# Earlier softmax-shift computation in the graph attention Vector loop, and a new split of the GELU hinge terms among Scalar, Vector and Tensor engines in the feed-forward phase

A Trainium2 kernel in raw Bass, reviewed for correctness before it was run.

## The reference

~~~python
import numpy as np
import jax
import jax.numpy as jnp
def _softmax(x, axis=-1):
    return jax.nn.softmax(x, axis=axis)
def _gelu(x):
    return jax.nn.gelu(x, approximate=True)
def _silu(x):
    return jax.nn.silu(x)
def _sigmoid(x):
    return jax.nn.sigmoid(x)
def _layernorm(x, axis=-1, eps=1e-05):
    m = jnp.mean(x, axis=axis, keepdims=True)
    v = jnp.var(x, axis=axis, keepdims=True)
    return (x - m) / jnp.sqrt(v + eps)
def _scatter_add(tgt, idx, src, axis=0):
    return tgt.at[idx].add(src)
def _segment_sum(src, seg, n):
    return jax.ops.segment_sum(src, seg, n)
kernel_name = 'mk_gps_d1_gnn_r8_04746c'
def setup_inputs(seed: int=0):
    np.random.seed(seed)
    _w = jnp.asarray
    def _rec_inputs():
        import jax
        import jax.numpy as jnp
        _gk = jax.random.key(seed)
        x = -0.0002117 + 1 * jax.random.normal(jax.random.fold_in(_gk, 1), (3125, 1024), jnp.float32)
        src = jax.random.randint(jax.random.fold_in(_gk, 2), (50000,), 0, 3125, jnp.int32)
        dst = jnp.minimum((3125 * jax.random.uniform(jax.random.fold_in(_gk, 3), (50000,)) ** 2.0).astype(jnp.int32), 24999)
        _o = jnp.argsort(dst, stable=True)
        src = src[_o]
        dst = dst[_o]
        return (x, src, dst)
    x, src, dst = _rec_inputs()
    def _L0_gnn_setup():
        import jax, jax.numpy as jnp
        import numpy as np
        N = 3125
        E = 50000
        H = 4
        C = 256
        D_IN = 1024
        NEG_SLOPE = 0.2
        key = jax.random.key(seed)
        k1, k2, k3, k4, k5, k6 = jax.random.split(key, 6)
        x = jax.random.normal(k1, (N, D_IN), dtype=jnp.float32)
        edge_index = jax.random.randint(k2, (2, E), 0, N, dtype=jnp.int64)
        scale = 1.0 / np.sqrt(D_IN)
        W = jax.random.normal(k3, (D_IN, H * C), dtype=jnp.float32) * scale
        att_src = jax.random.normal(k4, (H, C), dtype=jnp.float32) * 0.1
        att_dst = jax.random.normal(k5, (H, C), dtype=jnp.float32) * 0.1
        bias = jax.random.normal(k6, (H * C,), dtype=jnp.float32) * 0.01
        return {'x': x, 'edge_index': edge_index, 'W': W, 'att_src': att_src, 'att_dst': att_dst, 'bias': bias}
    _L0_gnn_all = _L0_gnn_setup()
    _L0_gnn_in = {k: v for k, v in _L0_gnn_all.items() if k in ('W', 'att_src', 'att_dst', 'bias')}
    del _L0_gnn_all
    def _L0_mix_setup():
        import jax, jax.numpy as jnp
        import numpy as np
        DIM = 1024
        NUM_HEADS = 16
        HEAD_DIM = DIM // NUM_HEADS
        key = jax.random.key(seed)
        ks = jax.random.split(key, 9)
        s = 1.0 / np.sqrt(DIM)
        x = jax.random.normal(ks[0], (8, 512, DIM), dtype=jnp.float32)
        Wq = jax.random.uniform(ks[1], (DIM, DIM), jnp.float32, -s, s)
        bq = jax.random.uniform(ks[2], (DIM,), jnp.float32, -s, s)
        Wk = jax.random.uniform(ks[3], (DIM, DIM), jnp.float32, -s, s)
        bk = jax.random.uniform(ks[4], (DIM,), jnp.float32, -s, s)
        Wv = jax.random.uniform(ks[5], (DIM, DIM), jnp.float32, -s, s)
        bv = jax.random.uniform(ks[6], (DIM,), jnp.float32, -s, s)
        Wo = jax.random.uniform(ks[7], (DIM, DIM), jnp.float32, -s, s)
        bo = jax.random.uniform(ks[8], (DIM,), jnp.float32, -s, s)
        return {'x': x, 'Wq': Wq, 'bq': bq, 'Wk': Wk, 'bk': bk, 'Wv': Wv, 'bv': bv, 'Wo': Wo, 'bo': bo}
    _L0_mix_all = _L0_mix_setup()
    _L0_mix_in = {k: v for k, v in _L0_mix_all.items() if k in ('Wq', 'bq', 'Wk', 'bk', 'Wv', 'bv', 'Wo', 'bo')}
    del _L0_mix_all
    def _L0_ffn_setup():
        import jax, jax.numpy as jnp
        import numpy as np
        MANT_BITS = 8
        _PWL_X = jnp.linspace(-4.0, 4.0, 33, dtype=jnp.float32)
        _PWL_Y = 0.5 * _PWL_X * (1.0 + jax.lax.erf(_PWL_X / jnp.sqrt(jnp.float32(2.0))))
        def float2fix(x, mantissa_bits):
            s = jnp.float32(2.0 ** mantissa_bits)
            q = jnp.round(x * s) / s
            return x + jax.lax.stop_gradient(q - x)
        def pwlin_gelu_basic(x, mantissa_bits_in, mantissa_bits_out):
            xq = float2fix(x, mantissa_bits_in)
            y = jnp.interp(xq, _PWL_X, _PWL_Y)
            y = jnp.where(xq > 4.0, xq, jnp.where(xq < -4.0, jnp.float32(0.0), y))
            return float2fix(y, mantissa_bits_out)
        key = jax.random.key(seed)
        k_x, k_w1, k_b1, k_w2, k_b2 = jax.random.split(key, 5)
        dim, ff_dim = (1024, 512)
        B, S = (32, 512)
        sc1 = 1.0 / np.sqrt(dim)
        sc2 = 1.0 / np.sqrt(ff_dim)
        return {'x': jax.random.normal(k_x, (B, S, dim), dtype=jnp.float32), 'w1': jax.random.uniform(k_w1, (dim, ff_dim), jnp.float32, -sc1, sc1), 'b1': jax.random.uniform(k_b1, (ff_dim,), jnp.float32, -sc1, sc1), 'w2': jax.random.uniform(k_w2, (ff_dim, dim), jnp.float32, -sc2, sc2), 'b2': jax.random.uniform(k_b2, (dim,), jnp.float32, -sc2, sc2)}
    _L0_ffn_all = _L0_ffn_setup()
    _L0_ffn_in = {k: v for k, v in _L0_ffn_all.items() if k in ('w1', 'b1', 'w2', 'b2')}
    del _L0_ffn_all
    return {'x': x, 'src': src, 'dst': dst, 'L0_gnn_W': _L0_gnn_in['W'], 'L0_gnn_att_src': _L0_gnn_in['att_src'], 'L0_gnn_att_dst': _L0_gnn_in['att_dst'], 'L0_gnn_bias': _L0_gnn_in['bias'], 'L0_mix_Wq': _L0_mix_in['Wq'], 'L0_mix_bq': _L0_mix_in['bq'], 'L0_mix_Wk': _L0_mix_in['Wk'], 'L0_mix_bk': _L0_mix_in['bk'], 'L0_mix_Wv': _L0_mix_in['Wv'], 'L0_mix_bv': _L0_mix_in['bv'], 'L0_mix_Wo': _L0_mix_in['Wo'], 'L0_mix_bo': _L0_mix_in['bo'], 'L0_ffn_w1': _L0_ffn_in['w1'], 'L0_ffn_b1': _L0_ffn_in['b1'], 'L0_ffn_w2': _L0_ffn_in['w2'], 'L0_ffn_b2': _L0_ffn_in['b2']}
def reference(x, src, dst, L0_gnn_W, L0_gnn_att_src, L0_gnn_att_dst, L0_gnn_bias, L0_mix_Wq, L0_mix_bq, L0_mix_Wk, L0_mix_bk, L0_mix_Wv, L0_mix_bv, L0_mix_Wo, L0_mix_bo, L0_ffn_w1, L0_ffn_b1, L0_ffn_w2, L0_ffn_b2):
    import jax
    import jax.numpy as jnp
    def _L0_gnn_ref(x, edge_index, W, att_src, att_dst, bias):
        import jax, jax.numpy as jnp
        import numpy as np
        N = 3125
        E = 50000
        H = 4
        C = 256
        D_IN = 1024
        NEG_SLOPE = 0.2
        xp = (x @ W).reshape(N, H, C)
        a_src = jnp.einsum('nhc,hc->nh', xp, att_src)
        a_dst = jnp.einsum('nhc,hc->nh', xp, att_dst)
        loops = jnp.arange(N, dtype=edge_index.dtype)
        src = jnp.concatenate([edge_index[0], loops])
        dst = jnp.concatenate([edge_index[1], loops])
        e = jax.nn.leaky_relu(a_src[src] + a_dst[dst], NEG_SLOPE)
        m = jax.ops.segment_max(e, dst, num_segments=N)
        ee = jnp.exp(e - m[dst])
        z = jax.ops.segment_sum(ee, dst, num_segments=N)
        alpha = ee / z[dst]
        msgs = xp[src] * alpha[:, :, None]
        out = jax.ops.segment_sum(msgs, dst, num_segments=N)
        out = out.reshape(N, H * C) + bias
        return jax.nn.relu(out)
    def _L0_mix_ref(x, Wq, bq, Wk, bk, Wv, bv, Wo, bo):
        import jax, jax.numpy as jnp
        import numpy as np
        DIM = 1024
        NUM_HEADS = 16
        HEAD_DIM = DIM // NUM_HEADS
        B, P, D = x.shape
        H, Hd = (NUM_HEADS, HEAD_DIM)
        Q = (x @ Wq.T + bq).reshape(B, P, H, Hd)
        K = (x @ Wk.T + bk).reshape(B, P, H, Hd)
        V = (x @ Wv.T + bv).reshape(B, P, H, Hd)
        Q = jax.nn.elu(Q) + 1.0
        K = jax.nn.elu(K) + 1.0
        KV = jnp.einsum('bphd,bphe->bhde', K, V)
        out = jnp.einsum('bphd,bhde->bphe', Q, KV)
        Z = jnp.einsum('bphd,bhd->bph', Q, K.sum(axis=1))
        out = out / (Z[..., None] + 1e-06)
        out = out.reshape(B, P, D)
        return out @ Wo.T + bo
    def _L0_ffn_ref(x, w1, b1, w2, b2):
        import jax, jax.numpy as jnp
        import numpy as np
        MANT_BITS = 8
        _PWL_X = jnp.linspace(-4.0, 4.0, 33, dtype=jnp.float32)
        _PWL_Y = 0.5 * _PWL_X * (1.0 + jax.lax.erf(_PWL_X / jnp.sqrt(jnp.float32(2.0))))
        def float2fix(x, mantissa_bits):
            s = jnp.float32(2.0 ** mantissa_bits)
            q = jnp.round(x * s) / s
            return x + jax.lax.stop_gradient(q - x)
        def pwlin_gelu_basic(x, mantissa_bits_in, mantissa_bits_out):
            xq = float2fix(x, mantissa_bits_in)
            y = jnp.interp(xq, _PWL_X, _PWL_Y)
            y = jnp.where(xq > 4.0, xq, jnp.where(xq < -4.0, jnp.float32(0.0), y))
            return float2fix(y, mantissa_bits_out)
        h = jnp.einsum('bsd,df->bsf', x, w1) + b1
        h = float2fix(h, MANT_BITS)
        h = pwlin_gelu_basic(h, MANT_BITS, MANT_BITS)
        h = float2fix(h, MANT_BITS)
        out = jnp.einsum('bsf,fd->bsd', h, w2) + b2
        return float2fix(out, MANT_BITS)
    edge_index = jnp.stack([src, dst])
    xn = _layernorm(x, axis=-1)
    x = x + _L0_gnn_ref(xn, edge_index, L0_gnn_W, L0_gnn_att_src, L0_gnn_att_dst, L0_gnn_bias) + _L0_mix_ref(xn[None], L0_mix_Wq, L0_mix_bq, L0_mix_Wk, L0_mix_bk, L0_mix_Wv, L0_mix_bv, L0_mix_Wo, L0_mix_bo)[0]
    x = x + _L0_ffn_ref(_layernorm(x, axis=-1)[None], L0_ffn_w1, L0_ffn_b1, L0_ffn_w2, L0_ffn_b2)[0]
    return x
_drawn_inputs = setup_inputs
def setup_inputs(seed=0):
    import zlib
    import numpy as np
    out = dict(_drawn_inputs(seed))
    spreads = {}
    factors = {'L0_gnn_bias': 7.922,
     'L0_mix_Wq': 8.0,
     'L0_mix_bq': 64.0,
     'L0_mix_Wk': 8.0,
     'L0_mix_bk': 64.0,
     'L0_mix_Wv': 8.0,
     'L0_mix_bv': 5.475,
     'L0_mix_Wo': 5.191,
     'L0_mix_bo': 3.415,
     'L0_ffn_b1': 8.0}
    for name, (base, spread) in spreads.items():
        noise = np.random.default_rng([zlib.crc32(name.encode()), seed]).standard_normal(out[name].shape)
        drawn = base * np.exp(spread * noise) if base else spread * noise
        out[name] = jnp.asarray(drawn.astype(out[name].dtype))
    for name, factor in factors.items():
        out[name] = (out[name] * factor).astype(out[name].dtype)
    return out
~~~

## The kernel before

This version passed the check below.

Parts that the change does not touch are left out, as marked.

~~~python
import math
import concourse.bass as bass
from concourse import mybir
from contextlib import ExitStack
F32 = mybir.dt.float32
F32R = mybir.dt.float32r
BF16 = mybir.dt.bfloat16
I32 = mybir.dt.int32
U32 = mybir.dt.uint32
ALU = mybir.AluOpType
ACT = mybir.ActivationFunctionType
AX = mybir.AxisListType
N = 3125
D = 1024
E = 50000
H, C = 4, 256
MH, MD = 16, 64
F = 512
T = 125
NT = N // T
KB = D // 128
FB = F // 128
CH = 125
NCH = E // CH
PAIR = 2
CPT1, CPT2 = 6, 10
FULL = 112
CB = 4
CR = NCH // CB
ZW, ZN = 1527, 50
CNT = 128 * ZW * ZN
UW = 625
UB = UW // T
UC = N // UW
UN = H * UC
SLOPE = 0.2
LN_EPS = 1e-5
NEWTON = 4
LN_STEPS = 7 + 2 * NEWTON
Z_EPS = 1e-6
NEVER = -3.0e38
ROUND = 1.5 * 2.0 ** 15
KNOTS = [0.25 * i for i in range(17)]
EVEN = [0.5 * x * math.erf(x / math.sqrt(2.0)) for x in KNOTS]
KINKS = [4.0 * (EVEN[i + 1] - EVEN[i]) - (4.0 * (EVEN[i] - EVEN[i - 1]) if i else 0.0) for i in range(16)]
# ... lines 46 to 55 left out
def gps_layer(nc, x, src, dst, gnn_w, att_src, att_dst, gnn_bias, wq, bq, wk, bk, wv, bv, wo, bo,
              w1, b1, w2, b2, out):
    counts = nc.dram_tensor("counts", (CNT,), F32).ap()
# ... lines 59 to 62 left out
    keys_dram = nc.dram_tensor("edge_keys", (E,), F32).ap()
    xnT_dram = nc.dram_tensor("xnT", (NT * 128, KB * T), F32).ap()
    base_dram = nc.dram_tensor("base", (N, D), F32).ap()
    gat_dram = nc.dram_tensor("gat", (N, D), F32).ap()
    asrc_dram = nc.dram_tensor("asrc", (H * N,), F32).ap()
    outer = ExitStack()
    with outer:
        def keep(name, shape, dt=F32):
            return outer.enter_context(nc.sbuf_tensor(name, shape, dt))
# ... lines 72 to 74 left out
        with ExitStack() as first:
            edges = Edges(nc, first)
            kv_sum = first.enter_context(nc.sbuf_tensor("kv_sum", [MD, MH, MD], F32))
            k_sum = first.enter_context(nc.sbuf_tensor("k_sum", [T, D], F32))
# ... lines 79 to 82 left out
        with ExitStack() as second:
            values_whole = second.enter_context(nc.sbuf_tensor("values", [128, NT, D], F32))
# ... lines 85 to 91 left out
def allocators(nc, st, tag):
    def sb(name, shape, dt=F32):
        return st.enter_context(nc.sbuf_tensor(f"{tag}_{name}", shape, dt))
    def ps(name, shape):
        return st.enter_context(nc.psum_tensor(f"{tag}_{name}", shape, F32))
    def sem(name):
        return st.enter_context(nc.semaphore(f"{tag}_{name}"))
# ... lines 99 to 162 left out
def project(nc, psum, xT, w, done, halves=(0, 1), before=None):
    for half in halves:
        cols = slice(half * 512, (half + 1) * 512)
        last = product(nc, psum[0:T, cols], lambda s, b: xT[:, s, b, 0:T], lambda m, b: w[:, m, b, cols], KB, before)
    last.then_inc(done, 1)
def turn_rows(nc, tr, rows, ident, done):
    for b in range(KB):
        last = nc.tensor.transpose(tr[:, b, 0:T], rows[:, b * 128:(b + 1) * 128], ident[0:T, 0:T])
    last.then_inc(done, 1)
def high(nc, out, source):
    return nc.scalar.activation(out, source, ACT.Copy)
def low(nc, out, source, high_part):
    return nc.vector.tensor_tensor(out, source, high_part.bitcast(F32), ALU.subtract)
class Edges:
    def __init__(self, nc, st):
        def sb(name, shape, dt=F32):
            return st.enter_context(nc.sbuf_tensor(f"E_{name}", shape, dt))
        def sem(name):
            return st.enter_context(nc.semaphore(f"E_{name}"))
# ... lines 182 to 200 left out
    STEPS = staticmethod(lambda cpt: 1 + 2 * cpt + 3)
# ... lines 202 to 244 left out
class SplitWeights:
    def __init__(self, nc, st, tag, todo, ident, raw):
# ... lines 247 to 251 left out
        self.blocks = [(w, place, o) for w, place in todo for o in range(KB)]
    def load(self, sp, which):
        for r in which:
            w, _, o = self.blocks[r]
            if r >= self.ring:
                sp.wait_ge(self.turned, r - self.ring + 1)
            sp.dma_start(self.raw[:, r % self.ring, :], w[o * 128:(o + 1) * 128, :]).then_inc(self.raw_loaded[r % self.ring], 16)
    def turn(self, pe, which):
        for r in which:
            pe.wait_ge(self.raw_loaded[r % self.ring], 16 * (r // self.ring + 1))
            if r >= 2:
                pe.wait_ge(self.low_ready, r - 1)
            for i in range(KB):
                last = self.nc.tensor.transpose(self.tr[:, r % 2, i, :], self.raw[:, r % self.ring, i * 128:(i + 1) * 128], self.ident[:, :])
            last.then_inc(self.turned, 1)
    def highs(self, r):
        return sum(len(place.shape) == 4 for _, place, _ in self.blocks[:r + 1])
    def take_high(self, act, which):
        for r in which:
            _, place, o = self.blocks[r]
            if len(place.shape) == 4:
                act.wait_ge(self.turned, r + 1)
                high(self.nc, place[:, 0, :, o * 128:(o + 1) * 128], self.tr[:, r % 2, :, :]).then_inc(self.high_ready, 1)
    def take_low(self, dve, which):
        for r in which:
            _, place, o = self.blocks[r]
# ... lines 278 to 284 left out
def keys_and_values(nc, st, a):
# ... lines 286 to 294 left out
    with ExitStack() as pst:
# ... lines 296 to 307 left out
        with nc.Block() as block:
            @block.sync
            def _(sp):
# ... lines 311 to 313 left out
                weights.load(sp, blocks)
                sp.wait_ge(weights.turned, len(blocks))
                for tile, row in ((bk_row, a["bk"]), (bv_row, a["bv"])):
                    sp.dma_start(tile[:, :], row.partition_broadcast(T)).then_inc(rows_loaded, 16)
# ... lines 318 to 343 left out
            def _(dve):
# ... lines 345 to 355 left out
                dve.wait_ge(xn_ready, 1)
                dve.wait_ge(weights.low_ready, len(blocks))
            @block.tensor
            def _(pe):
                pe.wait_ge(ident_ready, 1)
                pe.wait_ge(keys_made, 1)
                for b in range(CB):
                    last = nc.tensor.transpose(ktr[0:CH, b, 0:CR], key_c[:, b, :], ident[0:CR, 0:CR])
                last.then_inc(keys_turned, 1)
                weights.turn(pe, blocks)
    xT_whole = sb("xT_whole", [128, KB, T])
# ... lines 367 to 375 left out
    with nc.Block() as block:
# ... lines 377 to 399 left out
        def _(act):
            edges.load(act, a["keys_dram"], 0, CPT1, 0)
            def take(g, slot):
                act.wait_ge(turned, g + 1)
                nc.scalar.activation(xT_whole[:, :, :], tr[:, :, 0:T], ACT.Copy).then_inc(xT_copied, 1)
                act.wait_ge(xT_copied, g + 1)
                high(nc, xT[:, slot, 0, :, :], xT_whole[:, :, :]).then_inc(xT_high, 1)
            take(0, 0)
            def body(g, n):
# ... lines 409 to 418 left out
        def _(dve):
# ... lines 420 to 426 left out
            def body(g, n):
# ... lines 428 to 436 left out
                nc.vector.scalar_tensor_tensor(out=k[:, :], in0=k[:, :], scalar=0.0, in1=ex[:, :],
                                               op0=ALU.max, op1=ALU.add).then_inc(k_ready, 1)
                def values_of(half):
                    cols = slice(half * 512, (half + 1) * 512)
# ... lines 441 to 457 left out
        def _(pe):
            pe.wait_ge(xn_ready, 1)
            turn_rows(nc, tr, rows, ident, turned)
            def body(g, n):
# ... lines 462 to 470 left out
                for h in range(MH):
                    if h % (MH // 2) == 0:
                        pe.wait_ge(v_ready, g * 2 + h // (MH // 2) + 1)
                    cols = slice(h * MD, (h + 1) * MD)
                    m = nc.tensor.matmul(kv[:, h, :], v[:, cols], k[:, cols], start=True, stop=True)
                m.then_inc(kv_done, 1)
            over_tiles(pe, body)
def linear_attention(nc, st, a):
# ... lines 479 to 488 left out
    with ExitStack() as pst:
# ... lines 490 to 499 left out
        with nc.Block() as block:
# ... lines 501 to 518 left out
            def _(dve):
# ... lines 520 to 531 left out
                dve.wait_ge(mixer_low, KB)
            @block.tensor
            def _(pe):
                pe.wait_ge(ones_ready, 1)
                for half in range(2):
                    cols = slice(half * 512, (half + 1) * 512)
                    m = nc.tensor.matmul(mm[0:T, 1, cols], ones[:, :], k_sum[:, cols], start=True, stop=True)
                m.then_inc(ks_done, 1)
                weights.turn(pe, range(KB))
# ... lines 541 to 544 left out
                for j in range(KB):
# ... lines 546 to 548 left out
                    for half in range(2):
                        cols = slice(half * 512, (half + 1) * 512)
                        m = nc.tensor.matmul(mm[:, j % 2, cols], kv_pairs[:, j, :], woT[:, j, cols], start=True, stop=True)
                    m.then_inc(mixed, 1)
    xT, qT = sb("xT", [128, 2, KB, T], F32R), sb("qT", [128, 2, KB, T], F32R)
# ... lines 554 to 563 left out
    ONE = dict(lead=1, step=1, tail=1)
    with nc.Block() as block:
# ... lines 566 to 605 left out
        def _(dve):
# ... lines 607 to 620 left out
            def body(g, n):
# ... lines 622 to 631 left out
                nc.vector.scalar_tensor_tensor(out=q[:, :], in0=q[:, :], scalar=0.0, in1=ex[:, :],
                                               op0=ALU.max, op1=ALU.add).then_inc(q_plus, 1)
                dve.wait_ge(q_plus, g + 1)
                chain.step(nc.vector.tensor_tensor(qk[:, :], q[:, :], ks_row[:, :], ALU.mult))
# ... lines 636 to 651 left out
            finish(NT - 1)
        @block.tensor
        def _(pe):
            def query(g):
# ... lines 656 to 672 left out
def graph_values(nc, st, a):
# ... lines 674 to 689 left out
    HALVES = (slice(0, D // 2), slice(D // 2, D))
    with nc.Block() as block:
# ... lines 692 to 723 left out
        def _(dve):
# ... lines 725 to 733 left out
            def body(g, n):
# ... lines 735 to 738 left out
                for half in range(2):
                    chain.settle()
                    dve.wait_ge(copied, g * 2 + 5 + half)
                    for i, (terms, row) in enumerate(((asrc, as_row), (adst, ad_row))):
                        for h in (2 * half, 2 * half + 1):
                            cols = slice(h * C, (h + 1) * C)
                            last = nc.vector.tensor_tensor_reduce(
                                out=product[:, i * 2 + h % 2, :], in0=v_ps[n % 2][0:T, cols], in1=row[:, cols], scale=1.0,
                                scalar=0.0, op0=ALU.mult, op1=ALU.add, accum_out=terms[:, h:h + 1])
                            if half == 0 or i == 0 or h < H - 1:
                                chain.step(last)
                last.then_inc(summed, 1)
                dve.wait_ge(summed, g + 3)
                chain.step(nc.vector.tensor_copy(asrc_all[:, :, bass.ds(g, 1)], asrc[:, :].unsqueeze(2)))
                chain.step(nc.vector.tensor_copy(adst_all[:, bass.ds(g, 1), :], adst[:, :].unsqueeze(1)))
            over_tiles(dve, body, chain=chain, steps=2 * H - 1 + 2)
            chain.settle()
        @block.tensor
        def _(pe):
            pe.sem_inc(copied, 4)
            pe.sem_inc(summed, 2)
            def body(g, n):
# ... lines 761 to 763 left out
                project(nc, v_ps[n % 2], xT[:, n % 2, :, :, :], w, done,
                        before=None if fixed(g, 1) else lambda b: pe.wait_ge(w_low, b + 1))
            over_tiles(pe, body, lead=1)
def graph_attention(nc, st, a):
# ... lines 768 to 778 left out
    aT = sb("aT", [H * NT, T])
    top_parts, top = sb("top_parts", [T, H, UC]), sb("top", [T, H])
    raised = sb("raised", [T, H])
    bdst = sb("bdst", [T, H])
    shift, low_shift = sb("shift", [T, 2, H]), sb("low_shift", [T, 2, H])
    total_parts = sb("total_parts", [T, 2, H, UC])
    total, inverse = sb("total", [T, H]), sb("inverse", [T, H])
    acc = ps("acc", [128, D])
    tr = ps("tr", [128, 2, 2, 512])
    aps = ps("aps", [128, 512])
    terms_turned, terms_copied, terms_stored = sem("terms_turned"), sem("terms_copied"), sem("terms_stored")
    row_loaded = [sem(f"row_loaded{c}") for c in range(UC)]
    bias_loaded = sem("bias_loaded")
    count_loaded = [sem(f"count_loaded{i}") for i in range(2)]
# ... lines 793 to 796 left out
    gat_free, gat_stored, link, seen = sem("gat_free"), sem("gat_stored"), sem("link"), sem("seen")
    def unit(u, slot):
        return (u % UN) // UC, (u % UC) * UW, (slot + u // UN) % 2
    with nc.Block() as block:
        @block.sync
        def _(sp):
# ... lines 803 to 806 left out
            sp.wait_ge(terms_stored, 16)
            for c in range(UC):
                cols = slice(c * UW, (c + 1) * UW)
                sp.dma_start(asrc_row[:, :, cols], a["asrc_dram"].rearrange("(h n) -> h n", h=H)[:, cols]
# ... lines 811 to 823 left out
        def _(act):
            for c in range(UC):
                act.wait_ge(row_loaded[c], 16)
            act.wait_ge(max_ready, 2)
            def high_branch(u, slot):
                h, s, sl = unit(u, slot)
                nc.scalar.activation(probs[:, u % 4, :], asrc_row[:, h, s:s + UW], ACT.Exp,
                                     bias=shift[:, sl, h:h + 1]).then_inc(high_ready, 1)
            def low_branch(u, slot):
                h, s, sl = unit(u, slot)
                nc.scalar.activation(low[:, u % 2, :], asrc_row[:, h, s:s + UW], ACT.Exp, scale=SLOPE,
                                     bias=low_shift[:, sl, h:h + 1]).then_inc(low_ready, 1)
# ... lines 836 to 840 left out
            def body(g, n):
                slot, last = n % 2, not fixed(g, 0, NT - 2)
                for u in range(UN):
                    more = not last or u + 3 < UN
                    if more:
                        if u + 3 == UN:
                            act.wait_ge(max_ready, g * 2 + 4)
                        act.wait_ge(turned, g * UN + u + 1)
                        high_branch(u + 3, slot)
                    act.wait_ge(turned, g * UN + u + 1)
                    nc.scalar.activation(probsT[:, u % 2, 0:4, :], tr[0:T, u % 2, 0, 0:4 * T].rearrange("p (b t) -> p b t", b=4),
                                         ACT.Copy).then_inc(copied, 1)
                    nc.scalar.activation(probsT[:, u % 2, 4, :], tr[0:T, u % 2, 1, 0:T], ACT.Copy).then_inc(copied, 1)
                    if more:
                        act.wait_ge(joined, g * UN + u + 2)
                        low_branch(u + 3, slot)
            over_tiles(act, body)
        STEPS = UC + H * UC + 4 + 2 * 3
        @block.vector
        def _(dve):
# ... lines 861 to 863 left out
            chain.step(nc.vector.memset(top[:, :], 0.0))
            def absences(slot, c):
                chain.settle()
                chain.step(nc.vector.tensor_scalar(absent[:, :], count[:, slot, c * UW:(c + 1) * UW], 0.0, NEVER,
                                                   ALU.is_equal, ALU.mult))
            def part_of_max(n):
                c, h = n // H, n % H
                chain.step(nc.vector.tensor_tensor_reduce(
                    out=scratch[:, n % 2, :], in0=absent[:, :], in1=asrc_row[:, h, c * UW:(c + 1) * UW],
                    scale=1.0, scalar=NEVER, op0=ALU.add, op1=ALU.max, accum_out=top_parts[:, h, c:c + 1]))
            def maximum(g, slot):
                chain.step(nc.vector.tensor_copy(bdst[:, :].unsqueeze(1), adst_all[:, bass.ds(g, 1), :]))
                chain.settle()
                chain.step(nc.vector.tensor_reduce(top[:, :], top_parts[:, :, :], AX.X, ALU.max))
                chain.settle()
                chain.step(nc.vector.tensor_tensor(raised[:, :], top[:, :], bdst[:, :], ALU.add))
                chain.settle()
                chain.step(nc.vector.scalar_tensor_tensor(out=top[:, :], in0=raised[:, :], scalar=SLOPE, in1=raised[:, :],
                                                          op0=ALU.mult, op1=ALU.max))
                chain.settle()
                nc.vector.tensor_tensor(shift[:, slot, :], bdst[:, :], top[:, :], ALU.subtract).then_inc(max_ready, 1)
                nc.vector.scalar_tensor_tensor(out=low_shift[:, slot, :], in0=bdst[:, :], scalar=SLOPE, in1=top[:, :],
                                               op0=ALU.mult, op1=ALU.subtract).then_inc(max_ready, 1)
            def weigh(u, slot, count_u):
                h, s, sl = unit(u, slot)
                dve.wait_ge(low_ready, count_u)
                nc.vector.tensor_tensor(probs[:, u % 4, :], probs[:, u % 4, :], low[:, u % 2, :], ALU.max).then_inc(joined, 1)
                dve.wait_ge(joined, count_u)
                nc.vector.scalar_tensor_tensor(out=probs[:, u % 4, :], in0=probs[:, u % 4, :], scalar=1.0,
                                               in1=count[:, sl, s:s + UW], op0=ALU.min, op1=ALU.mult,
                                               accum_out=total_parts[:, sl, h, u % UC:u % UC + 1]).then_inc(weighted, 1)
            def finish(half, slot, units):
                hs = slice(2 * half, 2 * half + 2)
                dve.wait_ge(weighted, units)
                chain.step(nc.vector.tensor_reduce(total[:, hs], total_parts[:, slot, hs, :], AX.X, ALU.add))
                chain.settle()
                chain.step(nc.vector.reciprocal(inverse[:, hs], total[:, hs]))
# ... lines 901 to 906 left out
                    if h % 2 == 0:
                        chain.step(ins)
                ins.then_inc(halves_ready, 1)
            dve.wait_ge(count_loaded[0], 32)
            for n in range(H * UC):
                if n % H == 0:
                    absences(0, n // H)
                    dve.wait_ge(row_loaded[n // H], 16)
                if n % 2 == 0:
                    chain.settle()
                    dve.sem_inc(seen, 1)
                part_of_max(n)
            chain.settle()
            maximum(0, 0)
            for u in range(2):
                weigh(u, 0, u + 1)
            dve.wait_ge(bias_loaded, 16)
            ahead_of_tiles(chain)
            def body(g, n):
                slot, last = n % 2, not fixed(g, 0, NT - 2)
                for u in range(UN):
                    spread = not last and 1 <= u <= 3 * UC
                    part, third = (u - 1) // 3, (u - 1) % 3
                    if spread and third == 0:
                        if part == 0:
                            dve.wait_ge(count_loaded[1 - slot], (g + 1 - (1 - slot)) * 16 + 32)
                        absences(1 - slot, part)
                    if not last or u + 2 < UN:
                        weigh(u + 2, slot, g * UN + u + 3)
                    if spread:
                        chain.settle()
                        dve.sem_inc(seen, 1)
                        for h in ((0, 1), (2,), (3,))[third]:
                            part_of_max(part * H + h)
                    if not last and u == 3 * UC + 1:
                        chain.settle()
                        maximum(g + 1, 1 - slot)
                    if u == 0 and fixed(g, 1):
                        finish(1, 1 - slot, g * UN)
                    if u == 11:
                        dve.wait_ge(gat_free, g + 1)
                        finish(0, slot, g * UN + UN // 2)
            over_tiles(dve, body, lead=1, tail=2, chain=chain, steps=STEPS)
            finish(1, (NT - 1) % 2, NT * UN)
        @block.tensor
        def _(pe):
            pe.sem_inc(halves_ready, 2)
            nc.tensor.transpose(aps[0:H * NT, 0:T], asrc_all[:, :, :].rearrange("p h t -> p (h t)"), ident[0:T, 0:T]).then_inc(terms_turned, 1)
            def turn(u, count_u):
                pe.wait_ge(weighted, count_u)
                for b in range(UB):
                    into = tr[0:T, u % 2, b // 4, (b % 4) * T:(b % 4 + 1) * T]
                    m = nc.tensor.transpose(into, probs[:, u % 4, b * T:(b + 1) * T], ident[0:T, 0:T])
                m.then_inc(turned, 1)
            turn(0, 1)
            def body(g, n):
                slot, last = n % 2, not fixed(g, 0, NT - 2)
                for u in range(UN):
                    if not last or u + 1 < UN:
                        turn(u + 1, g * UN + u + 2)
                    h = u // UC
                    if u % (2 * UC) == 0:
                        pe.wait_ge(halves_ready, g * 2 + 1 + u // (2 * UC))
                    pe.wait_ge(copied, g * (2 * UN) + 2 * u + 2)
                    for b in range(UB):
                        t = (u % UC) * UB + b
                        m = nc.tensor.matmul(acc[0:T, h * C:(h + 1) * C], probsT[:, u % 2, b, :], values[:, t, h * C:(h + 1) * C],
                                             start=(t == 0), stop=(t == NT - 1))
                    m.then_inc(multiplied, 1)
            over_tiles(pe, body)
def feed_forward(nc, st, a):
    sb, ps, sem = allocators(nc, st, "F")
    ident = a["ident"]
    w1, w2 = sb("w1", [128, 2, KB, F], F32R), sb("w2", [128, 2, FB, D], F32R)
    b1_row, b2_row = sb("b1_row", [T, F]), sb("b2_row", [T, D])
    KN, PE_TERMS = len(KINKS), 13
    kinks = sb("kinks", [T, 2, KN, T], F32R)
    base_in, gat_in = sb("base_in", [T, D]), sb("gat_in", [T, D])
    RING = 4
    x1 = sb("x1", [T, RING, D])
    xn = sb("xn", [T, D])
    stats, moments, root = sb("stats", [T, 2, 6]), sb("moments", [T, 2]), sb("root", [T, 5])
    xT = sb("xT", [128, 2, KB, T], F32R)
    work = sb("work", [T, 4, F])
    hid, magnitude, halves, gelu = (work[:, i, :] for i in range(4))
    terms = sb("terms", [T, PE_TERMS, F], F32R)
    folded = sb("folded", [T, KN - PE_TERMS, F])
    geluT = sb("geluT", [128, 2, FB, T], F32R)
    fed = sb("fed", [T, D])
    knots = sb("knots", [T, KN])
    tr, hid_ps = ps("tr", [128, KB, 128]), ps("hid_ps", [T, F])
    even_ps, gelu_tr, fed_ps = ps("even_ps", [T, F]), ps("gelu_tr", [128, FB, 128]), ps("fed_ps", [128, D])
    raw1, raw2, kink_row = sb("raw1", [128, KB, F]), sb("raw2", [128, FB, D]), sb("kink_row", [T, KN])
    kinks_whole = work[:, :, :].rearrange("p i f -> p (i f)")[:, 0:KN * T].rearrange("p (i t) -> p i t", i=KN)
    in_loaded, xn_ready, turned, xT_high, xT_low = sem("in_loaded"), sem("xn_ready"), sem("turned"), sem("xT_high"), sem("xT_low")
    hid_done, hid_fixed, size_ready = sem("hid_done"), sem("hid_fixed"), sem("size_ready")
    terms_scalar, terms_vector, even_done = sem("terms_scalar"), sem("terms_vector"), sem("even_done")
    gelu_ready, gelu_turned, gelu_high, gelu_low = sem("gelu_ready"), sem("gelu_turned"), sem("gelu_high"), sem("gelu_low")
    fed_done, fed_free = sem("fed_done"), sem("fed_free")
    fed_fixed, out_ready, out_stored, out_free = sem("fed_fixed"), sem("out_ready"), sem("out_stored"), sem("out_free")
    stats_seen, link = sem("stats_seen"), sem("link")
    w_loaded, biases_loaded = [sem("w1_loaded"), sem("w2_loaded")], sem("biases_loaded")
    w_high, w_low, kinks_ready = [sem("w1_high"), sem("w2_high")], [sem("w1_low"), sem("w2_low")], sem("kinks_ready")
    kinks_made, kinks_high = sem("kinks_made"), sem("kinks_high")
    def parts_of(raw):
        k = raw.shape[1] // 2
        return slice(0, k), slice(k, 2 * k)
    BY_SCALAR = range(1, 13)
    BY_VECTOR = range(13, PE_TERMS)
    FOLDED = range(PE_TERMS, KN)
    TILES = dict(lead=1, step=RING, tail=2)
    with nc.Block() as block:
        @block.sync
        def _(sp):
            sp.sem_inc(out_free, 1)
            def load(g):
                load_rows(sp, base_in, rows_of(a["base_dram"], g), in_loaded)
                load_rows(sp, gat_in, rows_of(a["gat_dram"], g), in_loaded)
            def keep_out(g):
                sp.wait_ge(out_ready, g + 1)
                store_rows(sp, rows_of(a["out"], g), fed, out_stored)
                sp.wait_ge(out_stored, g * 32 + 32)
                sp.sem_inc(out_free, 1)
            load(0)
            for i, (raw, w) in enumerate(((raw1, a["w1"]), (raw2, a["w2"]))):
                sp.dma_start(raw[:, :, :], w.rearrange("(k p) n -> p k n", p=128)).then_inc(w_loaded[i], 16)
            sp.dma_start(b1_row[:, :], a["b1"].partition_broadcast(T)).then_inc(biases_loaded, 16)
            sp.dma_start(b2_row[:, :], a["b2"].partition_broadcast(T)).then_inc(biases_loaded, 16)
            sp.wait_ge(xn_ready, 1)
            load(1)
            sp.wait_ge(xn_ready, 2)
            load(2)
            def body(g, n):
                if fixed(g, 0, NT - 4):
                    sp.wait_ge(xn_ready, g + 3)
                    load(g + 3)
# ... lines 1043 to 1047 left out
        def _(act):
# ... lines 1049 to 1051 left out
            def some_terms(g):
                act.wait_ge(size_ready, g + 1)
                for i in BY_SCALAR:
                    nc.scalar.activation(terms[:, i, :], magnitude[:, :], ACT.Relu, bias=knots[:, i:i + 1]).then_inc(terms_scalar, 1)
            def weights(i, w, raw):
                act.wait_ge(w_loaded[i], 16)
                for part in parts_of(raw):
                    high(nc, w[:, 0, part, :], raw[:, part, :]).then_inc(w_high[i], 1)
            act.wait_ge(kinks_made, 1)
            high(nc, kinks[:, 0, :, :], kinks_whole).then_inc(kinks_high, 1)
            weights(0, w1, raw1)
            split(0)
# ... lines 1064 to 1075 left out
        def _(dve):
# ... lines 1077 to 1079 left out
            def layernorm(g, n):
# ... lines 1081 to 1084 left out
                chain.step(nc.vector.scalar_tensor_tensor(out=here, in0=gat_in[:, :], scalar=0.0, in1=base_in[:, :],
                                                          op0=ALU.max, op1=ALU.add))
                chain.settle()
                normalise(nc, chain, here, xn[:, :], stats, moments, root, stats_seen).then_inc(xn_ready, 1)
            def split(g):
                dve.wait_ge(xT_high, g + 1)
                low(nc, xT[:, 1, :, :], tr[:, :, 0:T], xT[:, 0, :, :]).then_inc(xT_low, 1)
            def finish(g, n):
                dve.wait_ge(fed_done, g + 1)
                dve.wait_ge(out_free, g + 1)
                nc.vector.tensor_tensor(fed[:, :], fed_ps[0:T, :], b2_row[:, :], ALU.add).then_inc(fed_free, 1)
                dve.wait_ge(fed_free, g + 2)
                fix(fed[:, :], fed[:, :]).then_inc(fed_fixed, 1)
                dve.wait_ge(fed_fixed, g + 1)
                nc.vector.tensor_tensor(fed[:, :], fed[:, :], x1[:, n % RING, :], ALU.add).then_inc(out_ready, 1)
            def hidden(g):
                dve.wait_ge(hid_done, g + 1)
                chain.step(nc.vector.tensor_tensor(hid[:, :], hid_ps[:, :], b1_row[:, :], ALU.add))
            def first_half(g):
                chain.settle()
                fix(hid[:, :], hid[:, :]).then_inc(hid_fixed, 1)
                dve.wait_ge(hid_fixed, g + 1)
                chain.step(nc.vector.scalar_tensor_tensor(out=magnitude[:, :], in0=hid[:, :], scalar=-1.0, in1=hid[:, :],
                                                          op0=ALU.mult, op1=ALU.max))
                chain.settle()
                nc.vector.tensor_scalar(magnitude[:, :], magnitude[:, :], 4.0, None, ALU.min).then_inc(size_ready, 1)
                dve.wait_ge(size_ready, g + 1)
                for i in (0, *BY_VECTOR):
                    nc.vector.tensor_scalar(terms[:, i, :], magnitude[:, :], -KNOTS[i], 0.0, ALU.add, ALU.max).then_inc(terms_vector, 1)
            def second_half():
                chain.step(nc.vector.tensor_scalar(halves[:, :], hid[:, :], -4.0, -4.0, ALU.max, ALU.add))
                for n, i in enumerate(FOLDED):
                    chain.step(nc.vector.tensor_scalar(folded[:, n, :], magnitude[:, :], -KNOTS[i], 0.0, ALU.add, ALU.max))
                chain.settle()
                chain.step(nc.vector.scalar_tensor_tensor(out=halves[:, :], in0=hid[:, :], scalar=4.0, in1=halves[:, :],
                                                          op0=ALU.max, op1=ALU.add))
                for n, i in enumerate(FOLDED):
                    chain.settle()
                    chain.step(nc.vector.scalar_tensor_tensor(out=halves[:, :], in0=folded[:, n, :], scalar=2 * KINKS[i],
                                                              in1=halves[:, :], op0=ALU.mult, op1=ALU.add))
            chain.step(nc.vector.memset(root[:, :], 0.0))
            for i in range(KN):
                chain.step(nc.vector.memset(knots[:, i:i + 1], -KNOTS[i]))
            chain.settle()
            def weights(i, w, raw):
                for n, part in enumerate(parts_of(raw)):
                    dve.wait_ge(w_high[i], n + 1)
                    low(nc, w[:, 1, part, :], raw[:, part, :], w[:, 0, part, :]).then_inc(w_low[i], 1)
            for i, kink in enumerate(KINKS):
                chain.step(nc.vector.memset(kink_row[:, i:i + 1], kink))
            chain.settle()
            nc.vector.tensor_tensor(kinks_whole, ident[0:T, 0:T].unsqueeze(1).to_broadcast([T, KN, T]),
                                    kink_row[:, :].unsqueeze(2).to_broadcast([T, KN, T]), ALU.mult).then_inc(kinks_made, 1)
            layernorm(0, 0)
            dve.wait_ge(kinks_high, 1)
            low(nc, kinks[:, 1, :, :], kinks_whole, kinks[:, 0, :, :]).then_inc(kinks_ready, 1)
            weights(0, w1, raw1)
            split(0)
# ... lines 1143 to 1151 left out
            def body(g, n):
# ... lines 1153 to 1156 left out
                chain.settle()
                dve.wait_ge(even_done, g + 1)
                chain.step(nc.vector.scalar_tensor_tensor(out=gelu[:, :], in0=halves[:, :], scalar=0.5, in1=even_ps[:, :],
                                                          op0=ALU.mult, op1=ALU.add))
                chain.settle()
                fix(gelu[:, :], gelu[:, :]).then_inc(gelu_ready, 1)
                if fixed(g, 0, NT - 2):
                    hidden(g + 1)
                dve.wait_ge(gelu_high, g + 1)
                low(nc, geluT[:, 1, :, :], gelu_tr[:, :, 0:T], geluT[:, 0, :, :]).then_inc(gelu_low, 1)
                if fixed(g, 0, NT - 2):
                    first_half(g + 1)
                if fixed(g, 0, NT - 3):
                    split(g + 2)
                if fixed(g, 0, NT - 2):
                    second_half()
            over_tiles(dve, body, chain=chain, steps=1 + LN_STEPS + 1 + 4 + 2 * len(FOLDED), **TILES)
            finish(NT - 1, NT - 1)
        @block.tensor
        def _(pe):
            pe.sem_inc(fed_free, 1)
            def turn(g):
                pe.wait_ge(xn_ready, g + 1)
                turn_rows(nc, tr, xn, ident, turned)
            def hidden(g):
                pe.wait_ge(xT_low, g + 1)
                product(nc, hid_ps[:, :], lambda s, b: xT[:, s, b, :], lambda m, b: w1[:, m, b, :], KB).then_inc(hid_done, 1)
            turn(0)
            pe.wait_ge(w_low[0], 2)
            hidden(0)
            turn(1)
            pe.wait_ge(kinks_ready, 1)
            def body(g, n):
                order = [(terms_vector, 1 + len(BY_VECTOR), [0, *BY_VECTOR]), (terms_scalar, len(BY_SCALAR), [*BY_SCALAR])]
                for ready, each, which in order:
                    for n_ready, i in enumerate(which):
                        pe.wait_ge(ready, g * each + n_ready + 1)
                        for s in range(2):
                            last = nc.tensor.matmul(even_ps[:, :], kinks[:, s, i, :], terms[:, i, :],
                                                    start=(i == 0 and s == 0), stop=(i == BY_SCALAR[-1] and s == 1))
                last.then_inc(even_done, 1)
                if fixed(g, 0, NT - 2):
                    hidden(g + 1)
                pe.wait_ge(gelu_ready, g + 1)
                for b in range(FB):
                    last = nc.tensor.transpose(gelu_tr[:, b, 0:T], gelu[:, b * 128:(b + 1) * 128], ident[0:T, 0:T])
                last.then_inc(gelu_turned, 1)
                if fixed(g, 0, NT - 3):
                    turn(g + 2)
                pe.wait_ge(gelu_low, g + 1)
                pe.wait_ge(fed_free, g + 1)
                if not fixed(g, 1):
                    pe.wait_ge(w_low[1], 2)
                for half in range(2):
                    cols = slice(half * 512, (half + 1) * 512)
                    last = product(nc, fed_ps[0:T, cols], lambda s, b: geluT[:, s, b, :], lambda m, b: w2[:, m, b, cols], FB)
                last.then_inc(fed_done, 1)
            over_tiles(pe, body, **TILES)
_INS = ["x", "src", "dst", "L0_gnn_W", "L0_gnn_att_src", "L0_gnn_att_dst", "L0_gnn_bias",
        "L0_mix_Wq", "L0_mix_bq", "L0_mix_Wk", "L0_mix_bk", "L0_mix_Wv", "L0_mix_bv", "L0_mix_Wo", "L0_mix_bo",
        "L0_ffn_w1", "L0_ffn_b1", "L0_ffn_w2", "L0_ffn_b2"]
def kernel(**inputs):
    import numpy as _np
    import concourse.bacc as _bacc
    from concourse import mybir as _mybir
    from concourse.bass_utils import run_bass_kernel_spmd as _run
    nc = _bacc.Bacc("TRN2", target_bir_lowering=False, num_devices=1)
    arrays, args = {}, []
    for name in _INS:
        arr = _np.ascontiguousarray(inputs[name])
        arrays[f"in_{name}"] = arr
        args.append(nc.dram_tensor(f"in_{name}", arr.shape, _mybir.dt.from_np(arr.dtype), kind="ExternalInput").ap())
    out = nc.dram_tensor("out", (N, D), F32, kind="ExternalOutput").ap()
# ... lines 1230 to 1233 left out
~~~

## The change

In graph attention the Vector engine now computes the next tile's shifts before it weighs unit 18 of the current tile, so that the Scalar engine, which needs those shifts to start the next tile, waits less. In the feed-forward phase one more hinge term of the piecewise-linear GELU goes through the Scalar engine and the PSUM accumulation, which leaves two terms to be folded on the Vector engine. Term zero has knot 0 and a non-negative input, so a plain copy replaces its add-and-max. Its semaphore is renamed `first_term`, and the matmul loop becomes a single pass over all terms.

~~~diff
--- before.py
+++ after.py
@@ -930,18 +930,18 @@
                     if spread and third == 0:
                         if part == 0:
                             dve.wait_ge(count_loaded[1 - slot], (g + 1 - (1 - slot)) * 16 + 32)
                         absences(1 - slot, part)
+                    if not last and u == 3 * UC + 1:
+                        chain.settle()
+                        maximum(g + 1, 1 - slot)
                     if not last or u + 2 < UN:
                         weigh(u + 2, slot, g * UN + u + 3)
                     if spread:
                         chain.settle()
                         dve.sem_inc(seen, 1)
                         for h in ((0, 1), (2,), (3,))[third]:
                             part_of_max(part * H + h)
-                    if not last and u == 3 * UC + 1:
-                        chain.settle()
-                        maximum(g + 1, 1 - slot)
                     if u == 0 and fixed(g, 1):
                         finish(1, 1 - slot, g * UN)
                     if u == 11:
                         dve.wait_ge(gat_free, g + 1)
@@ -978,9 +978,9 @@
     sb, ps, sem = allocators(nc, st, "F")
     ident = a["ident"]
     w1, w2 = sb("w1", [128, 2, KB, F], F32R), sb("w2", [128, 2, FB, D], F32R)
     b1_row, b2_row = sb("b1_row", [T, F]), sb("b2_row", [T, D])
-    KN, PE_TERMS = len(KINKS), 13
+    KN, PE_TERMS = len(KINKS), 14
     kinks = sb("kinks", [T, 2, KN, T], F32R)
     base_in, gat_in = sb("base_in", [T, D]), sb("gat_in", [T, D])
     RING = 4
     x1 = sb("x1", [T, RING, D])
@@ -999,9 +999,9 @@
     raw1, raw2, kink_row = sb("raw1", [128, KB, F]), sb("raw2", [128, FB, D]), sb("kink_row", [T, KN])
     kinks_whole = work[:, :, :].rearrange("p i f -> p (i f)")[:, 0:KN * T].rearrange("p (i t) -> p i t", i=KN)
     in_loaded, xn_ready, turned, xT_high, xT_low = sem("in_loaded"), sem("xn_ready"), sem("turned"), sem("xT_high"), sem("xT_low")
     hid_done, hid_fixed, size_ready = sem("hid_done"), sem("hid_fixed"), sem("size_ready")
-    terms_scalar, terms_vector, even_done = sem("terms_scalar"), sem("terms_vector"), sem("even_done")
+    terms_scalar, first_term, even_done = sem("terms_scalar"), sem("first_term"), sem("even_done")
     gelu_ready, gelu_turned, gelu_high, gelu_low = sem("gelu_ready"), sem("gelu_turned"), sem("gelu_high"), sem("gelu_low")
     fed_done, fed_free = sem("fed_done"), sem("fed_free")
     fed_fixed, out_ready, out_stored, out_free = sem("fed_fixed"), sem("out_ready"), sem("out_stored"), sem("out_free")
     stats_seen, link = sem("stats_seen"), sem("link")
@@ -1010,10 +1010,9 @@
     kinks_made, kinks_high = sem("kinks_made"), sem("kinks_high")
     def parts_of(raw):
         k = raw.shape[1] // 2
         return slice(0, k), slice(k, 2 * k)
-    BY_SCALAR = range(1, 13)
-    BY_VECTOR = range(13, PE_TERMS)
+    BY_SCALAR = range(1, PE_TERMS)
     FOLDED = range(PE_TERMS, KN)
     TILES = dict(lead=1, step=RING, tail=2)
     with nc.Block() as block:
         @block.sync
@@ -1108,10 +1107,9 @@
                                                           op0=ALU.mult, op1=ALU.max))
                 chain.settle()
                 nc.vector.tensor_scalar(magnitude[:, :], magnitude[:, :], 4.0, None, ALU.min).then_inc(size_ready, 1)
                 dve.wait_ge(size_ready, g + 1)
-                for i in (0, *BY_VECTOR):
-                    nc.vector.tensor_scalar(terms[:, i, :], magnitude[:, :], -KNOTS[i], 0.0, ALU.add, ALU.max).then_inc(terms_vector, 1)
+                nc.vector.tensor_copy(terms[:, 0, :], magnitude[:, :]).then_inc(first_term, 1)
             def second_half():
                 chain.step(nc.vector.tensor_scalar(halves[:, :], hid[:, :], -4.0, -4.0, ALU.max, ALU.add))
                 for n, i in enumerate(FOLDED):
                     chain.step(nc.vector.tensor_scalar(folded[:, n, :], magnitude[:, :], -KNOTS[i], 0.0, ALU.add, ALU.max))
@@ -1186,15 +1184,16 @@
             hidden(0)
             turn(1)
             pe.wait_ge(kinks_ready, 1)
             def body(g, n):
-                order = [(terms_vector, 1 + len(BY_VECTOR), [0, *BY_VECTOR]), (terms_scalar, len(BY_SCALAR), [*BY_SCALAR])]
-                for ready, each, which in order:
-                    for n_ready, i in enumerate(which):
-                        pe.wait_ge(ready, g * each + n_ready + 1)
-                        for s in range(2):
-                            last = nc.tensor.matmul(even_ps[:, :], kinks[:, s, i, :], terms[:, i, :],
-                                                    start=(i == 0 and s == 0), stop=(i == BY_SCALAR[-1] and s == 1))
+                for i in range(PE_TERMS):
+                    if i == 0:
+                        pe.wait_ge(first_term, g + 1)
+                    else:
+                        pe.wait_ge(terms_scalar, g * len(BY_SCALAR) + i)
+                    for s in range(2):
+                        last = nc.tensor.matmul(even_ps[:, :], kinks[:, s, i, :], terms[:, i, :],
+                                                start=(i == 0 and s == 0), stop=(i == PE_TERMS - 1 and s == 1))
                 last.then_inc(even_done, 1)
                 if fixed(g, 0, NT - 2):
                     hidden(g + 1)
                 pe.wait_ge(gelu_ready, g + 1)
~~~

## The check

The check is the build for the chip, then a run in the instruction-level simulator with its race detector on. The run must end, and the outputs must be finite and agree with the reference within bounds. The ways it can end:

A. it passes
B. a data race: two accesses to the same memory (SBUF, PSUM or DRAM) that nothing orders, a PSUM bank conflict among them
C. a semaphore race: a wait that different increments can meet, or an increment or clear that is not ordered with a wait and can change what the wait sees
D. deadlock or hang: instructions wait on each other for ever, whether the build finds the cycle, the simulator stops, or the run times out
E. NaN or inf turns up in an output or on the way
F. wrong values: finite, but they differ from the reference by more than the check allows
G. a read of memory that was never written or still holds another tile's data, or an access out of bounds
H. the build refuses the kernel: no space, an operand or instruction that the hardware rules do not allow, or a check of the builder such as low-precision accumulation
I. the chip stops the program with an error

## The review, before the run

**Move of `maximum`.** `UC` is 5 and `UN` is 20, so `u == 3 * UC + 1` is 16. The spread work ends at u = 15, so the move only swaps `maximum(g + 1, 1 - slot)` with `weigh(18)`.

- Inputs: the last `part_of_max` is a chain step at u = 15. `chain.settle()` still stands between it and the `tensor_reduce` over `top_parts`, as in the prologue's `chain.settle()` then `maximum(0, 0)`.
- Disjoint buffers: `maximum` touches `adst_all`, `top_parts`, `bdst`, `top`, `raised`, `shift` and `low_shift`. `weigh` touches `probs`, `low`, `count` and `total_parts`.
- Reuse of `shift[:, 1 - slot]`: its last readers are tile g-1's Scalar branches, ending with unit 19. The Vector engine waited for `low_ready` of g*UN at u = 17 of body g-1, so the skipped wait (g*UN + 19) is not needed.
- Reuse of `bdst` and `top`: the unchained `shift` and `low_shift` instructions of the previous `maximum` read them. The Scalar engine passed `max_ready` before producing tile g's `low_ready`, which the Vector engine has already awaited.
- Counts: `maximum(0, 0)` brings `max_ready` to 2 and `maximum(g + 1)` to 2g + 4. The Scalar engine waits for `g * 2 + 4` at u = 17.
- Chain: 5 absences, 20 partial maxima, 4 in `maximum` and 6 in the two `finish` calls make 35, which equals `STEPS`. The order changed, the total did not.
- Deadlock: `maximum` waits only on the Vector engine's own chain. `weigh(18)` needs `low_branch(18)`, issued at u = 15 after `joined` reaches g*UN + 17. That comes from `weigh(16)`, which is already done. No cycle appears.

**Term counts.** `KN` is 16. `BY_SCALAR` becomes 1..13 (13 terms) and `FOLDED` becomes 14 and 15. `BY_VECTOR` was already empty, so nothing is lost with it.
- `terms_scalar`: `some_terms` increments 13 times per tile. The Tensor engine waits for `g * len(BY_SCALAR) + i`, i = 1..13, so its final wait in a tile is 13(g + 1). The last value is 325.
- `first_term`: one increment per `first_half`, called for tiles 0..24. The wait is `g + 1`.
- Chain: the `2 * len(FOLDED)` in `steps` follows the new length, and `second_half` makes exactly that many folded steps. The copy of term zero is not chained, nor was its predecessor.
- Space: `terms` grows by 2048 bytes per partition and `folded` shrinks by 2048, so the total is unchanged.

**Reuse in feed-forward.** The Tensor engine reads `terms` until `even_done`. The Vector engine waits for `even_done, g + 1` before `first_half(g + 1)`, and `size_ready` then releases the Scalar engine. Both the copy and the new term 13 are therefore ordered after the old reads. The same wait protects `magnitude` from the longer Scalar list, because the Tensor engine awaits all 13 terms before `even_done`. `even_ps` restarts only after `first_term` of the next tile, which follows the Vector engine's read and the settle after it.

**Accumulation flags.** `start` is on i = 0, s = 0 and `stop` on i = 13, s = 1. Each step names one slot of `terms`, and all 14 are written.

**Numerics.** `magnitude` is a multiple of 1/256 in [0, 4], so the copy gives the same value as adding -0.0 and taking max with 0. Relu(m - 3.25) is exact too. `KINKS[13]` is about -0.004 and enters as high plus low halves, so moving it from the Vector fold to PSUM perturbs the sum far below the 1/256 rounding step. The fold used `2 * KINKS[i]` and is halved afterwards, so the weights agree.

**Operands.** `tensor_copy` reads fp32 and writes an F32R slot. It is a single-source Vector copy with matching [125, 512] shapes. The Vector engine already wrote F32R through `tensor_scalar` here.

**Least trust.** That copy's dtype pair is the only new instruction form. Second are the omitted Scalar and Vector lines of the feed-forward phase, in case one still names `terms_vector` or a literal 12. Nothing shown suggests either.

Chances: A 0.93, B 0.015, C 0.01, D 0.01, E 0.002, F 0.01, G 0.003, H 0.018, I 0.002.
Forecast: A.

## The result

The version passed the check.

## Which parts matter

Each of these was run through the same check:

- the change without its part at lines 934 to 934 (from `if not last or u + 2 < UN:`) of the kernel before: was refused by the build ("AssertionError: 31 /   line 89, in gps_layer: graph_attention(nc, st, locals()) /   line 859, in graph_attention: @block.vector")

## Why

**Chain total in graph attention.** A middle trip of the Vector body takes 5 steps in `absences`, 20 in `part_of_max`, 4 in `maximum` and 3 in each of two `finish` calls. That is 35, and `STEPS = UC + H * UC + 4 + 2 * 3` is also 35 with `UC` = 5 and `H` = 4.

The run with a part left out supports this. It kept the deletion of the old `maximum` call but not the new one. The build refused it with `AssertionError: 31`, in `graph_attention`, and 31 is 35 less the four chained steps of `maximum`. The assertion itself is not printed, but the number fits a check of the steps per trip against `STEPS`.

That run stops at the build, so it tests the count and not the new order. Had it been built, nothing would have raised `max_ready` past 2. The Scalar engine's `act.wait_ge(max_ready, g * 2 + 4)` would then never pass in tile 0 (not run).

**Order around the moved call.** At u = 16 the call now stands before `weigh(18)`.
- Inputs: the last `part_of_max` is at u = 15, and `chain.settle()` stands before the call, so `top_parts` is complete when `tensor_reduce` reads it.
- `shift` and `low_shift`, slot `1 - slot`: the last Scalar reader is `low_branch` of unit 19 of tile g-1. The Vector engine waited for `low_ready` of g*UN in body g-1, at u = 17, so the overwrite comes later. The wait that the call now precedes, g*UN + 19, is not needed for this.
- No cycle: the only waits in `maximum` are chain settles. The `low_branch(18)` that `weigh(18)` awaits is issued by the Scalar engine at u = 15, earlier than its `max_ready` wait at u = 17.

A move to before the last `part_of_max` at u = 15 would have read `top_parts` before all 20 partial maxima were in (not run).

**Term counts in the feed-forward phase.** `BY_SCALAR = range(1, PE_TERMS)` gives 13 increments of `terms_scalar` per tile. The Tensor engine's last wait in a tile is `g * len(BY_SCALAR) + i` with i = 13, which is 13(g + 1). `first_term` rises once per tile against `g + 1`.

Had `BY_SCALAR` stayed `range(1, 13)`, tile 0 would wait for 13 with only 12 given. The next increments need `first_half(1)`, which stands after the Vector engine's `dve.wait_ge(even_done, g + 1)`. That would hang (not run).

**Reuse of `terms`, `magnitude` and `even_ps`.** The Vector engine passes `even_done` of g + 1 before `first_half(g + 1)` rewrites `magnitude` and `terms[:, 0, :]`. The Scalar engine's new term 13 waits on `size_ready`, raised in that same `first_half`. The next `start` matmul waits on `first_term`, which follows the Vector read of `even_ps` and the settle after it.

**Space and numbers.** `terms` gains 2048 bytes per partition and `folded` loses 2048. The copy equals the old operation because `magnitude` is never negative and `KNOTS[0]` is 0. The fold used `2 * KINKS[i]` and was halved afterwards, so term 13 keeps its weight in PSUM.

**Not settled.** No run isolates the feed-forward edits or the new order, and no timing is shown. The pass covers them only together.

## On a chip

The new copy follows `dve.wait_ge(size_ready, g + 1)`, and the Trainium skill's page "VectorE: DVE Perf Modes" says that a same-engine read after write can see stale data on the chip and that a semaphore between the two removes this, so that hazard is closed by the code. Whether the chip multiplies the F32R terms as the simulator does, and whether the moved call saves time, rests on nothing shown.

## The review in hindsight

The forecast of A was right. For graph attention, the step that a run bears on is the sum "5 absences, 20 partial maxima, 4 in `maximum` and 6 in the two `finish` calls make 35, which equals `STEPS`". The refused run printed 31, which is this sum without the four steps of `maximum`, so it fits the total and the four counted for `maximum`; the split of the other 31 is not tested by it.

For the feed-forward phase the deciding step was 13 increments against a last wait of 13(g + 1), together with `even_done` standing before every rewrite. The place given least trust, the fp32 to F32R `tensor_copy`, was accepted by the build and gave values within the bounds. No real flaw appears in the review.

## What to carry to other kernels

When a call moves inside a loop whose semaphore steps are declared as a constant, recount the steps of a whole trip: the build here refused 31 steps where the code's own constant is 35. A matching count says nothing about order, so also check each buffer that the moved call writes against its last reader and the wait that covers it. When a split of work between engines changes, check that increments per trip, the multiplier in the wait, buffer sizes and loop ranges all derive from the same constant.
